# A change to a kernel

A Trainium2 kernel in Tile for eight cores. Each change is traced through the code before it is run; then its result is given, and at the end why.

## The inputs

From the reference program:

~~~python
kernel_name = 'mk_seq_postln_d1_jaxref_r8_cdbf9e'
_drawn_inputs = setup_float32
def setup_float32(seed: int=0):
    np.random.seed(seed)
    _w = jnp.asarray
    def _L0_attn_setup():
        import jax, jax.numpy as jnp
        import numpy as np
        N_HEADS = 16
        HEAD_DIM = 64
        DIM = 128
        BATCH = 2
        SEQ = 256
        key = jax.random.key(0)
        ks = jax.random.split(key, 6)
        hd = N_HEADS * HEAD_DIM
        scale_in = 1.0 / np.sqrt(DIM)
        scale_out = 1.0 / np.sqrt(hd)
        return {'x': jax.random.normal(ks[0], (BATCH, SEQ, DIM), dtype=jnp.float32), 'Wq': jax.random.normal(ks[1], (DIM, hd), dtype=jnp.float32) * scale_in, 'Wk': jax.random.normal(ks[2], (DIM, hd), dtype=jnp.float32) * scale_in, 'Wv': jax.random.normal(ks[3], (DIM, hd), dtype=jnp.float32) * scale_in, 'Wo': jax.random.normal(ks[4], (hd, DIM), dtype=jnp.float32) * scale_out, 'bo': jnp.zeros((DIM,), dtype=jnp.float32)}
    _L0_attn_in = _L0_attn_setup()
    def _L0_ffn_setup():
        import jax, jax.numpy as jnp
        import numpy as np
        TOP_K = 2
        key = jax.random.key(0)
        k1, k2, k3, k4 = jax.random.split(key, 4)
        B, S, H, F, E = (2, 256, 128, 352, 8)
        hidden_states = jax.random.normal(k1, (B, S, H), dtype=jnp.float32)
        wqkv = jax.random.normal(k2, (3 * E, H), dtype=jnp.float32) * 0.02
        w1 = jax.random.normal(k3, (E, 2 * F, H), dtype=jnp.float32) * 0.02
        w2 = jax.random.normal(k4, (E, H, F), dtype=jnp.float32) * 0.02
        return {'hidden_states': hidden_states, 'wqkv': wqkv, 'w1': w1, 'w2': w2}
    _L0_ffn_in = _L0_ffn_setup()
    _d = {'L0_attn_x': _L0_attn_in['x'], 'L0_attn_Wq': _L0_attn_in['Wq'], 'L0_attn_Wk': _L0_attn_in['Wk'], 'L0_attn_Wv': _L0_attn_in['Wv'], 'L0_attn_Wo': _L0_attn_in['Wo'], 'L0_attn_bo': _L0_attn_in['bo'], 'L0_ffn_wqkv': _L0_ffn_in['wqkv'], 'L0_ffn_w1': _L0_ffn_in['w1'], 'L0_ffn_w2': _L0_ffn_in['w2']}
    _x0 = _d['L0_attn_x']
    _d['L0_attn_x'] = jax.random.normal(jax.random.fold_in(jax.random.key(0), 1), (2, 1024, 128), dtype=_x0.dtype)
    del _x0
    return _d
def setup_float32(seed=0):
    import zlib
    import numpy as np
    out = dict(_drawn_inputs(seed))
    spreads = {'L0_attn_bo': (0.0, 0.1)}
    factors = {'L0_ffn_wqkv': 8.0, 'L0_ffn_w1': 8.0, 'L0_ffn_w2': 8.0}
    for name, (base, spread) in spreads.items():
        noise = np.random.default_rng([zlib.crc32(name.encode()), seed]).standard_normal(out[name].shape)
        drawn = base * np.exp(spread * noise) if base else spread * noise
        out[name] = jnp.asarray(drawn.astype(out[name].dtype))
    for name, factor in factors.items():
        out[name] = (out[name] * factor).astype(out[name].dtype)
    return out
def setup_inputs():
    return {k: jnp.asarray(v).astype(jnp.bfloat16) for k, v in setup_float32(0).items()}
~~~

## The kernel

This version passes the check below.

~~~python
from concourse import bass, mybir
from concourse.libnrt import PhysicalAddress, get_dma_mask_from_physical, logical_to_physical_core_id
F32, F16, BF16 = mybir.dt.float32, mybir.dt.float16, mybir.dt.bfloat16
ACT = mybir.ActivationFunctionType
ALU = mybir.AluOpType
AX = mybir.AxisListType.X
ENG = mybir.EngineType
def input_shard_spec():
    heads = ("core_b", "hbm")
    return {
        "L0_attn_x": ("core_a", None, None),
        "L0_attn_Wq": (None, heads),
        "L0_attn_Wk": (None, heads),
        "L0_attn_Wv": (None, heads),
        "L0_attn_Wo": (heads, None),
    }
def kernel(tc, ins, outs):
    nc = tc.nc
    x, Wq, Wk, Wv, Wo = (ins["L0_attn_" + n] for n in ("x", "Wq", "Wk", "Wv", "Wo"))
    bo, wqkv, w1, w2 = ins["L0_attn_bo"], ins["L0_ffn_wqkv"], ins["L0_ffn_w1"], ins["L0_ffn_w2"]
    out = outs[0]
    NP = 2
    with (
        tc.sbuf_pool(name="const", bufs=1) as cp,
        tc.sbuf_pool(name="work", bufs=1) as wp,
        tc.sbuf_pool(name="pp", bufs=4) as pp,
        tc.sbuf_pool(name="ff", bufs=3) as ff,
        tc.psum_pool(name="ps", bufs=2) as ps,
        tc.psum_pool(name="pa", bufs=2) as pa,
        tc.psum_pool(name="pm", bufs=2) as pm,
    ):
        xT = cp.tile([128, 1024], BF16, name="xT")
        nc.sync.dma_start_transpose(xT[:].unsqueeze(1), x[0, :, :])
        wq_s = cp.tile([128, 256], BF16, name="wq_s")
        wk_s = cp.tile([128, 256], BF16, name="wk_s")
        wv_s = cp.tile([128, 256], BF16, name="wv_s")
        nc.scalar.dma_start(out=wk_s[:], in_=Wk[:, :])
        nc.scalar.dma_start(out=wq_s[:], in_=Wq[:, :])
        nc.scalar.dma_start(out=wv_s[:], in_=Wv[:, :])
        w1T = cp.tile([128, 1, 5632], BF16, name="w1T")
        nc.sync.dma_start_transpose(w1T[:], w1[:, :, :].rearrange("e f d -> (e f) d"))
        w2T = cp.tile([128, 3, 1024], BF16, name="w2T")
        w2f = w2[:, :, :].rearrange("e h f -> (e h) f")
        nc.sync.dma_start_transpose(w2T[:, 0:2, :], w2f[:, 0:256])
        nc.sync.dma_start_transpose(w2T[:, 2:3, :], w2f[:, 224:352])
        wo_s = cp.tile([128, 2, 128], BF16, name="wo_s")
        nc.gpsimd.dma_start(out=wo_s[:], in_=Wo[:, :].rearrange("(c p) d -> p c d", p=128))
        bo_s = cp.tile([1, 128], BF16, name="bo_s")
        nc.gpsimd.dma_start(out=bo_s[:], in_=bo[:].unsqueeze(0))
        wr_s = cp.tile([24, 128], BF16, name="wr_s")
        nc.gpsimd.dma_start(out=wr_s[:], in_=wqkv[:, :])
        pid = nc.gpsimd.partition_id()
        j = pid % 4
        xm = cp.tile([128, NP, 128], BF16, name="xm")
        nc.gpsimd.dma_start(
            out=xm[:],
            in_=x[0, :, :].rearrange("(i t p) d -> t p i d", i=NP, t=4)[bass.ds(j, 1), :, :, :].rearrange("t p i d -> (t p) i d"),
        )
        warm = cp.tile([1, 1], F32, name="warm")
        nc.gpsimd.memset(warm[:], 0.0)
        nc.scalar.activation(warm[:], warm[:], ACT.Exp)
        idf = cp.tile([128, 128], F32, name="idf")
        nc.gpsimd.memset(idf[:], 0.0)
        nc.gpsimd.affine_select(out=idf[:], in_=idf[:], compare_op=ALU.not_equal, fill=1.0, base=0, pattern=[[-1, 128]], channel_multiplier=1)
        idb = cp.tile([128, 128], BF16, name="idb")
        nc.gpsimd.tensor_copy(idb[:], idf[:])
        idh = cp.tile([128, 128], F16, name="idh")
        nc.gpsimd.tensor_copy(idh[:], idf[:])
        ones = cp.tile([1, 128], BF16, name="ones")
        nc.gpsimd.memset(ones[:], 1.0)
        nhalf = cp.tile([128, 1], F32, name="nhalf")
        nc.gpsimd.memset(nhalf[:], -0.5)
        tri = cp.tile([128, 8, 8], F32, name="tri")
        nc.gpsimd.memset(tri[:], 1.0)
        nc.gpsimd.affine_select(out=tri[:], in_=tri[:], compare_op=ALU.is_gt, fill=0.0, base=0, pattern=[[1, 8], [-1, 8]], channel_multiplier=0)
        V = cp.tile([128, 8, 4, 65], F16, name="V")
        nc.gpsimd.memset(V[:, :, :, 64:65], 1.0)
        kT = [cp.tile([128, 1024], F16, name=f"kT{h}") for h in range(2)]
        qT = [cp.tile([128, 1024], F16, name=f"qT{h}") for h in range(2)]
        wrT = cp.tile([128, 24], F32, name="wrT")
        send1 = [wp.tile([128, 4, 128], F16, name=f"send1_{i}") for i in range(NP)]
        recv1 = [wp.tile([128, 4, 128], F16, name=f"recv1_{i}") for i in range(NP)]
        send2 = [wp.tile([128, 136], BF16, name=f"send2_{i}") for i in range(NP)]
        recv2 = [wp.tile([128, 8, 136], BF16, name=f"recv2_{i}") for i in range(NP)]
        rall = wp.tile([128, 32], F32, name="rall")
        shared = [t[:] for t in (*recv1, *recv2)]
        for i in range(NP):
            nc.gpsimd.memset(send2[i][:, 128:136], 0.0)
            nc.gpsimd.memset(recv2[i][:], 0.0)
        with tc.collective(replica_groups=[list(range(8))], shared_outs=shared, sems=2 * NP) as cc:
            with tc.manual_schedule(engines={ENG.PE, ENG.Activation, ENG.DVE}):
                body(tc, nc, cc, locals())
def sends(arm, parts, sem):
    base = arm.logical - arm.logical % 8
    src = arm.pa.phys
    taken, res = 0, []
    for rank, s, d, n in parts:
        dst = logical_to_physical_core_id(base + rank, arm.node_id_4, trn_type="TRN2")
        pa = PhysicalAddress.from_phys(dst)
        free = get_dma_mask_from_physical(src, dst) & ~taken
        mine = [e for e in range(16) if free >> e & 1][:n]
        assert len(mine) == n, (src, dst, free)
        mask = sum(1 << e for e in mine)
        taken |= mask
        res.append(bass.RemoteDMATransfer(
            dma_engine_mask=mask, srcs=[s], dsts=[bass.Dst(d, rid=pa.rid, pnc=pa.pnc, write_sem=sem.sem)]))
    return res
def body(tc, nc, cc, L):
    g = lambda *ns: [L[n] for n in ns]
    NP, cp, wp, pp, ff, ps, pa, pm = g("NP", "cp", "wp", "pp", "ff", "ps", "pa", "pm")
    xT, wq_s, wk_s, wv_s, w1T, w2T, wo_s, bo_s, wr_s, xm = g("xT", "wq_s", "wk_s", "wv_s", "w1T", "w2T", "wo_s", "bo_s", "wr_s", "xm")
    idf, idb, idh, ones, nhalf, tri, V, kT, qT, wrT = g("idf", "idb", "idh", "ones", "nhalf", "tri", "V", "kT", "qT", "wrT")
    send1, recv1, send2, recv2, rall, out = g("send1", "recv1", "send2", "recv2", "rall", "out")
    mm = nc.tensor.matmul
    def proj(w, dst, hp, c, eng):
        t = pm.tile([128, 512], F32, name="m")
        mm(t[:], lhsT=w[:, hp * 128:(hp + 1) * 128], rhs=xT[:, c * 512:(c + 1) * 512], start=True, stop=True)
        o = dst[hp][:, c * 512:(c + 1) * 512]
        (nc.scalar.copy if eng == "act" else nc.vector.tensor_copy)(o, t[:])
    def vproj(tp):
        t = pm.tile([128, 512], F32, name="m")
        for u in range(2):
            mm(t[:, u * 256:(u + 1) * 256], lhsT=xT[:, (2 * tp + u) * 128:(2 * tp + u + 1) * 128], rhs=wv_s[:], start=True, stop=True)
        nc.vector.tensor_copy(V[:, 2 * tp:2 * tp + 2, :, 0:64], t[:].rearrange("p (t h d) -> p t h d", t=2, h=4))
    St, Pt, av = {}, {}, {}
    def s_mm(u):
        i, hp, kt = u
        t = ps.tile([128, 2, 512], F32, name="s")
        for h in range(2):
            mm(t[:, h, :], lhsT=kT[hp][h * 64:(h + 1) * 64, kt * 128:(kt + 1) * 128],
               rhs=qT[hp][h * 64:(h + 1) * 64, i * 512:(i + 1) * 512], start=True, stop=True)
        St[u] = t
    def s_exp(u):
        p = pp.tile([128, 2, 512], F16, name="p")
        nc.scalar.activation(p[:], St.pop(u)[:], ACT.Exp, scale=0.125)
        Pt[u] = p
    def av_mm(u):
        i, hp, kt = u
        p = Pt.pop(u)
        for h in range(2):
            if kt == 0:
                av[i, hp, h] = pa.tile([128, 4, 65], F32, name="av")
            t = av[i, hp, h]
            for qs in range(4):
                mm(t[:, qs, :], lhsT=p[:, h, qs * 128:(qs + 1) * 128], rhs=V[:, kt, 2 * hp + h, :],
                   start=(kt == 0 and qs == 0), stop=(kt == 7), skip_group_check=True)
    asb, aT = {}, {}
    def norm(i, hp):
        if hp == 0:
            asb[i] = wp.tile([128, 2, 4, 2, 64], F16, name=f"asb{i}")
        for h in range(2):
            t = av.pop((i, hp, h))
            c = ((i * 2 + hp) * 2 + h) * 4
            r = rall[:, c:c + 4]
            nc.vector.reciprocal(r, t[:, :, 64])
            nc.vector.tensor_tensor(asb[i][:, hp, :, h, :], t[:, :, 0:64], r.unsqueeze(2).to_broadcast([128, 4, 64]), op=ALU.mult)
    def transp(i, hp):
        t = pm.tile([128, 4, 128], F16, name="m")
        for qs in range(4):
            nc.tensor.transpose(t[:, qs, :], asb[i][:, hp, qs, :, :].rearrange("p h d -> p (h d)"), idh[:])
        aT[i, hp] = wp.tile([128, 4, 128], F16, name=f"aT{i}{hp}")
        nc.vector.tensor_copy(aT[i, hp][:], t[:])
    def wo_send(i):
        t = pm.tile([128, 4, 128], F32, name="m")
        for qs in range(4):
            for hp in range(2):
                mm(t[:, qs, :], lhsT=aT[i, hp][:, qs, :], rhs=wo_s[:, hp, :], start=(hp == 0), stop=(hp == 1))
        nc.vector.tensor_copy(send1[i][:], t[:])
        for arm in tc.SwitchCoreId([ENG.Pool], n=256):
            r = arm.logical % 8
            jj, b4 = r % 4, r - r % 4
            cc.remote_dma_fused(sends(arm, [
                (b4 + k, send1[i][:, k, :], recv1[i][:, jj, :], 4) for k in range(4)], cc.sems[i]))
        cc.wait_inc(cc.sems[i], 16, acquire=[recv1[i][:]])
    def layernorm(src, dst, tag):
        st = ff.tile([128, 6], F32, name=f"st{tag}")
        nc.vector.bn_stats(out=st[:], in_=src)
        mv = ff.tile([128, 2], F32, name=f"mv{tag}")
        nc.vector.bn_aggr(out=mv[:], in_=st[:])
        ve = ff.tile([128, 1], F32, name=f"ve{tag}")
        nc.vector.tensor_scalar(ve[:], mv[:, 1:2], 1e-5, None, op0=ALU.add)
        rs = ff.tile([128, 1], F32, name=f"rs{tag}")
        nc.gpsimd.tensor_tensor(rs[:], ve[:], nhalf[:], op=ALU.pow)
        nc.vector.tensor_scalar(dst, src, mv[:, 0:1], rs[:, 0:1], op0=ALU.subtract, op1=ALU.mult)
    x1, x1T, x1Tb, gate, acc = {}, {}, {}, {}, {}
    def ln1(i):
        z = pm.tile([128, 128], F32, name="m")
        mm(z[:], lhsT=ones[:], rhs=bo_s[:], start=True, stop=False)
        mm(z[:], lhsT=idb[:], rhs=xm[:, i, :], start=False, stop=False)
        for k in range(4):
            mm(z[:], lhsT=idh[:], rhs=recv1[i][:, k, :], start=False, stop=(k == 3))
        x1[i] = wp.tile([128, 128], F32, name=f"x1_{i}")
        layernorm(z[:], x1[i][:], f"a{i}")
    def x1_t(i):
        t = pm.tile([128, 128], F32, name="m")
        nc.tensor.transpose(t[:], x1[i][:], idf[:])
        x1Tb[i] = wp.tile([128, 128], BF16, name=f"x1Tb{i}")
        nc.vector.tensor_copy(x1Tb[i][:], t[:])
        x1T[i] = wp.tile([128, 128], F32, name=f"x1T{i}")
        nc.vector.tensor_copy(x1T[i][:], t[:])
    def router(i):
        t = pm.tile([128, 24], F32, name="m")
        mm(t[:], lhsT=x1T[i][:], rhs=wrT[:], start=True, stop=True)
        m = ff.tile([128, 24], F32, name="mx")
        nc.vector.tensor_copy(m[:], t[:])
        T = lambda n, s=(128, 8, 8): ff.tile(list(s), F32, name=n)
        V_ = nc.vector
        qe = m[:, 0:8].unsqueeze(2).to_broadcast([128, 8, 8])
        kj = m[:, 8:16].unsqueeze(1).to_broadcast([128, 8, 8])
        vj = m[:, 16:24].unsqueeze(1).to_broadcast([128, 8, 8])
        o = T("r_o")
        V_.tensor_tensor(o[:], qe, kj, op=ALU.mult)
        mx = T("r_mx", (128, 8))
        V_.tensor_reduce(mx[:], o[:], op=ALU.max, axis=AX)
        V_.tensor_tensor(o[:], o[:], mx[:].unsqueeze(2).to_broadcast([128, 8, 8]), op=ALU.subtract)
        e = T("r_e")
        nc.scalar.activation(e[:], o[:], ACT.Exp)
        s = T("r_s", (128, 8))
        V_.tensor_reduce(s[:], e[:], op=ALU.add, axis=AX)
        V_.reciprocal(s[:], s[:])
        V_.tensor_tensor(e[:], e[:], vj, op=ALU.mult)
        l = T("r_l", (128, 8))
        V_.tensor_reduce(l[:], e[:], op=ALU.add, axis=AX)
        V_.tensor_tensor(l[:], l[:], s[:], op=ALU.mult)
        nm = T("r_nm", (128, 1))
        V_.tensor_reduce(nm[:], l[:], op=ALU.max, axis=AX, negate=True)
        ge = T("r_ge", (128, 8))
        nc.scalar.activation(ge[:], l[:], ACT.Exp, bias=nm[:, 0:1])
        le = l[:].unsqueeze(2).to_broadcast([128, 8, 8])
        lo = l[:].unsqueeze(1).to_broadcast([128, 8, 8])
        c1, c2 = T("r_c1"), T("r_c2")
        V_.tensor_tensor(c1[:], lo, le, op=ALU.is_gt)
        V_.tensor_tensor(c2[:], lo, le, op=ALU.is_equal)
        V_.tensor_tensor(c2[:], c2[:], tri[:], op=ALU.mult)
        V_.tensor_tensor(c1[:], c1[:], c2[:], op=ALU.add)
        rk = T("r_rk", (128, 8))
        V_.tensor_reduce(rk[:], c1[:], op=ALU.add, axis=AX)
        gs = T("r_gs", (128, 1))
        gg = T("r_gg", (128, 8))
        V_.scalar_tensor_tensor(gg[:], rk[:], 1.5, ge[:], op0=ALU.is_lt, op1=ALU.mult, accum_out=gs[:])
        V_.reciprocal(gs[:], gs[:])
        gate[i] = wp.tile([128, 8], F32, name=f"gate{i}")
        V_.tensor_scalar(gate[i][:], gg[:], gs[:, 0:1], 0.5, op0=ALU.mult, op1=ALU.mult)
    FO = (0, 128, 224)
    hts, us = {}, {}
    def ffn_h(i, e):
        t = ps.tile([128, 2, 512], F32, name="s")
        for w in range(2):
            for c in range(3):
                o = e * 704 + w * 352 + FO[c]
                mm(t[:, w, c * 128:(c + 1) * 128], lhsT=w1T[:, 0, o:o + 128], rhs=x1Tb[i][:], start=True, stop=True)
        hts[i, e] = t
    def ffn_act(i, e):
        t = hts.pop((i, e))
        th = ff.tile([128, 384], F32, name="th")
        nc.scalar.activation(th[:], t[:, 0, 0:384], ACT.Tanh, scale=0.5)
        u = ff.tile([128, 384], F32, name="u")
        nc.vector.scalar_tensor_tensor(u[:], th[:], 1.0, t[:, 0, 0:384], op0=ALU.add, op1=ALU.mult)
        h = ff.tile([128, 384], BF16, name="h")
        nc.vector.tensor_tensor(h[:], u[:], t[:, 1, 0:384], op=ALU.mult)
        us[i, e] = h
    def ffn_o(i, e):
        h = us.pop((i, e))
        t = pm.tile([128, 128], F32, name="m")
        for c in range(3):
            mm(t[:], lhsT=h[:, c * 128:(c + 1) * 128], rhs=w2T[:, c, e * 128:(e + 1) * 128], start=(c == 0), stop=(c == 2))
        a = x1[i] if e == 0 else acc[i]
        b = ff.tile([128, 128], F32, name=f"acc{i}")
        nc.vector.scalar_tensor_tensor(b[:], t[:], gate[i][:, e:e + 1], a[:], op0=ALU.mult, op1=ALU.add)
        acc[i] = b
    def flags():
        a = wp.tile([128, 32], F32, name="fl_a")
        b = wp.tile([128, 32], F32, name="fl_b")
        n = wp.tile([128, 1], F32, name="fl_n")
        nc.vector.tensor_scalar(a[:], rall[:], 4.0, None, op0=ALU.is_le)
        nc.vector.scalar_tensor_tensor(b[:], rall[:], 1.0 / 60000.0, a[:], op0=ALU.is_ge, op1=ALU.mult, accum_out=n[:])
        nc.vector.tensor_scalar(send2[NP - 1][:, 128:129], n[:], 31.5, None, op0=ALU.is_lt)
    def fin(i):
        layernorm(acc[i][:], send2[i][:, 0:128], f"b{i}")
        for arm in tc.SwitchCoreId([ENG.Pool], n=256):
            r = arm.logical % 8
            cc.remote_dma_fused(sends(arm, [(0, send2[i][:], recv2[i][:, r, :], 8)], cc.sems[NP + i]))
            if r == 0:
                cc.wait_inc(cc.sems[NP + i], 64, acquire=[recv2[i][:]])
        o = out[:, :, :].rearrange("b (i t p) d -> b i p t d", i=NP, t=4)
        for b in range(2):
            nc.sync.dma_start(out=o[b, i], in_=recv2[i][:, b * 4:b * 4 + 4, 0:128])
    proj(wk_s, kT, 0, 0, "act")
    proj(wq_s, qT, 0, 0, "dve")
    units = [(i, hp, kt) for i in range(NP) for hp in range(2) for kt in range(8)]
    filler = {
        0: [lambda: vproj(0), lambda: proj(wk_s, kT, 0, 1, "dve")],
        1: [lambda: vproj(1)], 2: [lambda: vproj(2)], 3: [lambda: vproj(3)],
        4: [lambda: proj(wk_s, kT, 1, 0, "dve")], 5: [lambda: proj(wq_s, qT, 1, 0, "dve")],
        6: [lambda: proj(wk_s, kT, 1, 1, "dve")], 8: [lambda: proj(wq_s, qT, 0, 1, "dve")],
        10: [lambda: proj(wq_s, qT, 1, 1, "dve")],
    }
    def wr_t():
        t = pm.tile([128, 24], BF16, name="m")
        nc.tensor.transpose(t[:], wr_s[:], idb[0:24, 0:24])
        nc.vector.tensor_copy(wrT[:], t[:])
        nc.vector.memset(w2T[0:32, 2, :], 0.0)
    filler[12] = [wr_t]
    B = 16
    filler.setdefault(B + 1, []).append(lambda: transp(0, 1))
    filler.setdefault(B + 1, []).append(lambda: wo_send(0))
    filler.setdefault(9, []).append(lambda: transp(0, 0))
    filler.setdefault(B + 9, []).append(lambda: transp(1, 0))
    filler.setdefault(B + 5, []).append(lambda: ln1(0))
    filler.setdefault(B + 6, []).append(lambda: x1_t(0))
    filler.setdefault(B + 6, []).append(lambda: router(0))
    hsched = {B + 7 + e: e for e in range(8)}
    slots = []
    for n, u in enumerate(units):
        slots.append(("s", u))
        if n in hsched:
            slots.append(("h", (0, hsched[n])))
    def produce(k):
        kind, a = slots[k]
        s_mm(a) if kind == "s" else ffn_h(*a)
    produce(0)
    produce(1)
    n = 0
    for k, (kind, a) in enumerate(slots):
        if kind == "s":
            s_exp(a)
        else:
            ffn_act(*a)
        if kind == "s" and n in filler:
            for f in filler[n]:
                f()
        if k + 2 < len(slots):
            produce(k + 2)
        if kind == "s":
            av_mm(a)
            if a[2] == 7:
                norm(a[0], a[1])
            n += 1
        else:
            ffn_o(*a)
    i = NP - 1
    transp(i, 1)
    wo_send(i)
    fin(0)
    flags()
    ln1(i)
    x1_t(i)
    router(i)
    ffn_h(i, 0)
    for e in range(8):
        if e < 7:
            ffn_h(i, e + 1)
        ffn_act(i, e)
        ffn_o(i, e)
    fin(i)
~~~

## The check

Each version is built for the chip and then run in the instruction-level simulator with its race detector on. The run must end, and the outputs must be finite and agree with the reference within bounds. A version can fail by a data race, a semaphore race, a deadlock, NaN or inf, wrong values, a read of memory that it has not written, or a refusal by the build. The simulator fills memory that was never written with NaN and refuses most reads of bytes that still belong to an earlier tile. Tile gives a tile its slot at its first write; tiles of one tag take their slots in the order in which the code first writes them, while other ready work may be reordered; a deadlock over slots is found when the kernel is built. The race detector takes semaphore waits and drains, with what follows from them, as order. Queue order serves between TensorE's matmuls and transposes, except in the row-tile case below; on another engine it does not order a compute instruction's write after an earlier compute instruction's read, whatever the distance. It also counts as data races, when nothing orders them, two engines on one PSUM bank and 32-partition quadrant, reads included; two matmuls from different row tiles of one tiling mode into one bank and quadrant; and two Pool instructions in which different Q7 cores both read or both write the same 16 partitions, the cores being counted from each operand's start partition. A wait on an engine's compute instruction covers its earlier compute instructions. Most reads of SBUF or PSUM bytes last written under another tensor's name are refused, padding included.

## Change 1, to the kernel above

~~~diff
--- before.py
+++ after.py
@@ -56,6 +56,15 @@
             out=xm[:],
             in_=x[0, :, :].rearrange("(i t p) d -> t p i d", i=NP, t=4)[bass.ds(j, 1), :, :, :].rearrange("t p i d -> (t p) i d"),
         )
+        pz = cp.tile([128, 1024], F32, name="pz")
+        nc.gpsimd.memset(pz[:], 2.0)
+        pb = cp.tile([128, 1024], F32, name="pb")
+        nc.gpsimd.memset(pb[:], 2.0)
+        po = cp.tile([128, 1024], F16, name="po")
+        nc.gpsimd.tensor_tensor(po[:], pz[:], pb[:], op=ALU.pow)
+        nc.gpsimd.tensor_tensor(po[:], pz[:], pb[:], op=ALU.mult)
+        nc.gpsimd.tensor_tensor(pb[:], pz[:], pb[:], op=ALU.mult)
+        nc.gpsimd.tensor_scalar(pb[:], pz[:], 2.0, None, op0=ALU.pow)
         warm = cp.tile([1, 1], F32, name="warm")
         nc.gpsimd.memset(warm[:], 0.0)
         nc.scalar.activation(warm[:], warm[:], ACT.Exp)
~~~

### Trace

1. There is one hunk, placed after the `xm` load and before `warm`.
 - It adds `pz` and `pb`, both [128, 1024] F32, and `po`, [128, 1024] F16, all in `cp` (bufs=1) under new names.
 - It adds two Pool memsets to 2.0.
 - It adds three Pool `tensor_tensor` instructions: pow into `po`, mult into `po`, mult into `pb`.
 - It adds one Pool `tensor_scalar` pow into `pb`.
 - It touches no PSUM, semaphore, DMA or shared buffer.

2. Does any name clash? The pools in scope are `cp, wp, pp, ff, ps, pa, pm`; the new variables are `pz, pb, po`. `body` receives `locals()` but fetches only listed names, such as `g("NP", "cp", "wp", "pp", "ff", "ps", "pa", "pm")`, and none of the three is listed. No other tile in `cp` has these names, so each has its own slot. Closed.

3. Is there space? The growth is 4096 + 4096 + 2048 = 10240 bytes per partition. Roughly, `cp` held 36 KiB (`w1T` 11264, `w2T` 6144, `kT` and `qT` 8192, `V` 4160, `xT` 2048 and smaller tiles), `wp` about 20 KiB, `pp` 4 × 2048 = 8 KiB, and `ff` about 3 × 8 KiB. That is near 90 KiB, and about 100 KiB with the growth. The Trainium skill's SBUF page gives about 208 KiB usable. There is ample margin.

4. Who writes the bytes read? `nc.gpsimd.memset(pz[:], 2.0)` fills all 1024 columns on 128 partitions, and the second memset does the same for `pb`. Every later read names `pz[:]` or `pb[:]` in full. `po` is never read. No NaN fill is reached.

5. Are the hazards ordered? In sequence:
 - pow reads `pz, pb` and writes `po`.
 - mult reads `pz, pb` and writes `po` again, a write after a write.
 - The next mult writes `pb`, which the two earlier instructions read, a write after reads.
 - The `tensor_scalar` writes `pb` again, after the mult's read and write of it.

 Pool queue order alone would not serve for the write after reads. These lines stand before `tc.manual_schedule(engines={ENG.PE, ENG.Activation, ENG.DVE})`, and Pool is not in that set in any case. They are ordinary tile accesses, whose read/write dependencies Tile tracks and turns into waits. Closed by the dependency tracking on `po` and `pb`.

6. Do different Q7 cores meet on the same 16 partitions? Every operand starts at partition 0 and spans 128, so core k reads and writes 16k to 16k+15 in all six instructions. The cross-core case needs differing start partitions, which none has. Closed by `[128, 1024]` and the full slices.

7. Is the in-place `nc.gpsimd.tensor_tensor(pb[:], pz[:], pb[:], op=ALU.mult)` sound? Output and second input share address, dtype and step exactly, so each element is read at the place it is written, with no shifted overlap. Its value is 4.0, and nothing reads it later. Sound.

8. Are operands legal? All are in SBUF, so the rule that GpSimd cannot touch PSUM is respected. F32 inputs with F16 output is a conversion on write; `po` receives 4.0, finite in F16. `ALU.pow` through Pool `tensor_tensor` already occurs in `layernorm`, there on [128, 1] F32. The new form is `tensor_scalar` with immediate 2.0 and `op0=ALU.pow`; the Trainium skill does not say whether Pool takes pow there. No accumulator is involved, so a low-precision accumulation check has nothing to refuse. A small risk of refusal stays open.

9. Does the delay alter the rest? The neighbours are the `xm` DMA before and the `warm` memset after. `warm`, `idf`, `idb`, `V`'s ones column, `recv2` zeros and `nhalf` may come several microseconds later on Pool. Their consumers are ordered by tile dependencies: `nc.scalar.activation(warm[:], warm[:], ACT.Exp)` waits on its memset, and the transposes wait on `idf`, `idb` or `idh`. No added instruction waits on PE, Activation or DVE, so no new cycle arises. Contention for the port shared with VectorE costs only time.

10. Does the cross-core exchange suffer? The `recv1`/`recv2` tiles are declared in `shared_outs`, and their memsets still precede the collective in code. Every core runs the same six additions, and the counts in `cc.wait_inc(cc.sems[i], 16, ...)` and `64` have no new contributor. Unchanged.

11. Weighing: the results are dead, so values cannot change. The riskiest new access is the overwrite of `pb` after two reads, closed by Tile's dependency waits outside the manual schedule. The remaining doubt is build acceptance of Pool `tensor_scalar` with pow. The forecast is that the version passes, merely slower at the start.

Verdict before the run: it passes the check (chance of passing: 85 in 100).

### Result

The version was refused by the build.

~~~text
AssertionError: tensor_scalar on nc.gpsimd: op0=pow and op1=bypass must each be one of bypass, add, subtract, mult, max, min, is_equal, is_gt, is_ge, is_le, is_lt, the Pool engine's TENSOR_SCALAR op set (neuron-cc: NCC_IXCG966 "Instruction engine check failed (Pool)"; a bit-vector op pair is a Vector-engine-only form there, NCC_IBIR766). not_equal and the bit-vector ops run on nc.vector.tensor_scalar; divide, pow, mod and abs_max on neither engine's tensor_scalar
~~~

## Trying a fix

Step 8 left this form open: the message refuses op0=pow on nc.gpsimd's tensor_scalar, and the change's last line is the only such one. VectorE's tensor_scalar refuses pow too, so the repair uses Pool's tensor_tensor pow; pz supplies both the base and the exponent 2.0, giving the intended 4.0 in pb.

~~~diff
--- before.py
+++ after.py
@@ -65,5 +65,5 @@
         nc.gpsimd.tensor_tensor(po[:], pz[:], pb[:], op=ALU.mult)
         nc.gpsimd.tensor_tensor(pb[:], pz[:], pb[:], op=ALU.mult)
-        nc.gpsimd.tensor_scalar(pb[:], pz[:], 2.0, None, op0=ALU.pow)
+        nc.gpsimd.tensor_tensor(pb[:], pz[:], pz[:], op=ALU.pow)
         warm = cp.tile([1, 1], F32, name="warm")
         nc.gpsimd.memset(warm[:], 0.0)
~~~

Pool tensor_tensor pow already stands in layernorm and in the change's first arithmetic line, so the op set no longer refuses it. Both inputs are the full pz, filled with 2.0, and no space is added. The write of pb after the preceding mult's accesses is tracked by Tile, outside the manual schedule. The remaining risk is a second fault in the build or run that the refusal hid, which looks small. Chance of passing: 91 in 100.

The patched version passed the check.

The run confirms that Pool `tensor_tensor` takes pow with `pz` as both inputs and that no second fault was hidden; the patched version was not run on a chip. The patch cures the fault for the check. It gives up the `tensor_scalar` form and its immediate 2.0. Taking `op0=ALU.mult` in that line was another mend: it keeps both and also yields 4.0, but no run tested it.

## Why change 1 failed

An op set belongs to one instruction on one engine; the refusal message is where this rule comes from. The omitted second operation counts as bypass, which is allowed, so pow alone fires the assertion while the kernel is being built, whatever the values or shapes. Before the change the kernel had no Pool `tensor_scalar` at all: `layernorm` takes its pow by Pool `tensor_tensor`.

On a chip. The build refuses this version, so no program exists and nothing reaches a chip.

The trace in hindsight. Step 8 went wrong. It singled out the deciding line, then left "a small risk of refusal" where the build refuses with certainty. The legality of pow in `tensor_tensor` stood beside it as support for a different instruction. Step 11 then took the overwrite of `pb` for the riskiest part and forecast a pass, which was wrong. The printed code gave a hint: `layernorm` does its add with `nc.vector.tensor_scalar`, but does the pow through a Pool `tensor_tensor` with `nhalf`, a tile that `kernel` fills with -0.5, where an immediate -0.5 would have saved a tile. That detour suggests that the scalar form is barred, though it does not prove it.

Step 5 says that the dependencies are tracked, and step 7 that the in-place mult is sound; the patched version keeps those lines, the last in `tensor_tensor` form, and passed. Step 1's count of three `tensor_tensor` and one `tensor_scalar` is right, as are the 10240 bytes of step 3. Step 10 speaks of memsets of both `recv1` and `recv2`, but the code clears `recv2` and the last eight columns of `send2`, and no memset writes `recv1`; the slip has no bearing on the refusal.

To carry over. When a change adds a Pool `tensor_scalar`, check each of its ops against that instruction's own set; pow accepted by Pool `tensor_tensor` says nothing for it. A tile of constants used where an immediate would do is a sign worth following.
